# A change to a kernel

A Trainium2 kernel in Tile. Each change is traced through the code before it is run; then its result is given, and at the end why.

## The inputs

From the reference program:

~~~python
kernel_name = 'mk_seq_preln_d1_jaxref_r4_ae8c2d'
_drawn_inputs = setup_inputs
def setup_inputs(seed: int=0):
    np.random.seed(seed)
    _w = jnp.asarray
    def _L0_attn_setup():
        import jax, jax.numpy as jnp
        import numpy as np
        B, N, DIM, H = (2, 512, 256, 16)
        DH = DIM // H
        SCALE = DH ** (-0.5)
        def _rotary_emb(n, d, dtype):
            inv_freq = 1.0 / 10000.0 ** (jnp.arange(0, d, 2, dtype=jnp.float32) / d)
            freqs = jnp.outer(jnp.arange(n, dtype=jnp.float32), inv_freq)
            return jnp.concatenate([freqs, freqs], axis=-1).astype(dtype)
        def _rotate_half(x):
            x1, x2 = jnp.split(x, 2, axis=-1)
            return jnp.concatenate([-x2, x1], axis=-1)
        def _apply_rotary(freqs, t):
            return t * jnp.cos(freqs) + _rotate_half(t) * jnp.sin(freqs)
        key = jax.random.key(seed)
        ks = jax.random.split(key, 4)
        x = jax.random.normal(ks[0], (B, N, DIM), dtype=jnp.float32)
        Wq = jax.random.normal(ks[1], (DIM, DIM), dtype=jnp.float32) * DIM ** (-0.5)
        Wkv = jax.random.normal(ks[2], (DIM, DIM), dtype=jnp.float32) * DIM ** (-0.5)
        Wout = jax.random.normal(ks[3], (DIM, DIM), dtype=jnp.float32) * DIM ** (-0.5)
        bout = jnp.zeros((DIM,), dtype=jnp.float32)
        return {'x': x, 'Wq': Wq, 'Wkv': Wkv, 'Wout': Wout, 'bout': bout}
    _L0_attn_in = _L0_attn_setup()
    def _L0_ffn_setup():
        import jax, jax.numpy as jnp
        import numpy as np
        B, S, D = (4, 1024, 256)
        DD = 4 * D
        N_EXPERTS = 8
        CAPACITY = 1.0
        LN_EPS = 1e-05
        key = jax.random.key(seed)
        ks = jax.random.split(key, 8)
        s1 = 1.0 / np.sqrt(D)
        s2 = 1.0 / np.sqrt(DD)
        return {'x': jax.random.normal(ks[0], (B, S, D), jnp.float32), 'gate_w': jax.random.normal(ks[1], (N_EXPERTS, D), jnp.float32) * 0.02, 'ln_w': jnp.ones((D,), jnp.float32), 'ln_b': jnp.zeros((D,), jnp.float32), 'fc1s': jax.random.normal(ks[2], (N_EXPERTS, DD, D), jnp.float32) * s1, 'b1s': jax.random.normal(ks[3], (N_EXPERTS, DD), jnp.float32) * s1, 'fc2s': jax.random.normal(ks[4], (N_EXPERTS, D, DD), jnp.float32) * s2, 'b2s': jax.random.normal(ks[5], (N_EXPERTS, D), jnp.float32) * s2}
    _L0_ffn_in = _L0_ffn_setup()
    _d = {'L0_attn_x': _L0_attn_in['x'], 'L0_attn_Wq': _L0_attn_in['Wq'], 'L0_attn_Wkv': _L0_attn_in['Wkv'], 'L0_attn_Wout': _L0_attn_in['Wout'], 'L0_attn_bout': _L0_attn_in['bout'], 'L0_ffn_gate_w': _L0_ffn_in['gate_w'], 'L0_ffn_ln_w': _L0_ffn_in['ln_w'], 'L0_ffn_ln_b': _L0_ffn_in['ln_b'], 'L0_ffn_fc1s': _L0_ffn_in['fc1s'], 'L0_ffn_b1s': _L0_ffn_in['b1s'], 'L0_ffn_fc2s': _L0_ffn_in['fc2s'], 'L0_ffn_b2s': _L0_ffn_in['b2s']}
    _x0 = _d['L0_attn_x']
    _d['L0_attn_x'] = jax.random.normal(jax.random.fold_in(jax.random.key(seed), 1), (8, 1024, 256), dtype=_x0.dtype)
    del _x0
    return _d
def setup_inputs(seed=0):
    import zlib
    import numpy as np
    out = dict(_drawn_inputs(seed))
    spreads = {'L0_attn_bout': (0.0, 0.1), 'L0_ffn_ln_w': (1.0, 0.6), 'L0_ffn_ln_b': (0.0, 0.8)}
    factors = {'L0_ffn_b1s': 8.0, 'L0_ffn_b2s': 8.0}
    for name, (base, spread) in spreads.items():
        noise = np.random.default_rng([zlib.crc32(name.encode()), seed]).standard_normal(out[name].shape)
        drawn = base * np.exp(spread * noise) if base else spread * noise
        out[name] = jnp.asarray(drawn.astype(out[name].dtype))
    for name, factor in factors.items():
        out[name] = (out[name] * factor).astype(out[name].dtype)
    return out
~~~

## The kernel

This version passes the check below.

~~~python
from contextlib import ExitStack
import concourse.bass as bass
import concourse.tile as tile
from concourse import mybir
from concourse.masks import make_identity
from concourse._compat import with_exitstack
F32 = mybir.dt.float32
F32R = mybir.dt.float32r
BF16 = mybir.dt.bfloat16
I32 = mybir.dt.int32
AF = mybir.ActivationFunctionType
ALU = mybir.AluOpType
AX = mybir.AxisListType
PSUM = bass.MemoryType.PSUM
DRAM = bass.MemoryType.DRAM
P = 128
H = 16
DH = 16
HS = 32
EPS = 1e-5
@with_exitstack
def preln_attention_moe_kernel(
    ctx: ExitStack,
    tc: tile.TileContext,
    x: bass.AP,
    wq: bass.AP,
    wkv: bass.AP,
    wout: bass.AP,
    bout: bass.AP,
    gate_t: bass.AP,
    ln_w: bass.AP,
    ln_b: bass.AP,
    fc1_t: bass.AP,
    b1_t: bass.AP,
    fc2_t: bass.AP,
    b2: bass.AP,
    cos_t: bass.AP,
    sin_t: bass.AP,
    out: bass.AP,
):
    nc = tc.nc
    B, N, D = x.shape
    E = gate_t.shape[1]
    FF = fc1_t.shape[2]
    T = N // P
    DC = D // P
    FC = FF // P
    NT = B * T
    K = B * N // E
    KT = K // P
    ROW = D + E
    NG = H // 4
    QW = 512
    assert DC == 2 and T == 8 and N == 2 * QW and K % (4 * P) == 0 and KT <= 8
    const = ctx.enter_context(tc.tile_pool(name="const", bufs=1))
    dram = ctx.enter_context(tc.tile_pool(name="scratch", bufs=1, space=DRAM))
    rows_d = dram.tile([B * N, ROW], F32, name="rows_d")
    out_rows = out.rearrange("b n d -> (b n) d")
    ident = const.tile([P, P], F32, name="ident")
    make_identity(nc, ident)
    mhalf = const.tile([P, T], F32, name="mhalf")
    nc.gpsimd.memset(mhalf, -0.5)
    scores = const.tile([P, E, NT], F32, name="scores")
    with ExitStack() as actx:
        wts = actx.enter_context(tc.tile_pool(name="wts", bufs=1))
        side = actx.enter_context(tc.tile_pool(name="side", bufs=2))
        one = actx.enter_context(tc.tile_pool(name="one", bufs=1))
        kq = actx.enter_context(tc.tile_pool(name="kq", bufs=3))
        prob = actx.enter_context(tc.tile_pool(name="prob", bufs=6))
        small = actx.enter_context(tc.tile_pool(name="small", bufs=2))
        ps_e = actx.enter_context(tc.tile_pool(name="ps_e", bufs=2, space=PSUM))
        ps_m = actx.enter_context(tc.tile_pool(name="ps_m", bufs=4, space=PSUM))
        actx.enter_context(tc.manual_schedule())
        T2 = T // 2
        LEAD = 13
        xt_first = side.tile([P, T2, D], F32, tag="x", name="x_0_0")
        nc.sync.dma_start(xt_first, x[0, 0:QW, :].rearrange("(t p) d -> p t d", p=P))
        wqkv = wts.tile([P, DC, 2, D], F32, name="wqkv")
        nc.scalar.dma_start(wqkv[:, :, 0, :], wq.rearrange("(c p) d -> p c d", p=P))
        nc.scalar.dma_start(wqkv[:, :, 1, :], wkv.rearrange("(c p) d -> p c d", p=P))
        cos = wts.tile([P, T, DH // 2], F32, name="cos")
        nc.sync.dma_start(cos, cos_t.rearrange("(t p) d -> p t d", p=P))
        sin = wts.tile([P, T, 2, DH // 2], F32, name="sin")
        nc.sync.dma_start(
            sin.rearrange("p t a d -> p t (a d)"), sin_t.rearrange("(t p) d -> p t d", p=P)
        )
        wo = wts.tile([P, DC, D], F32, name="wo")
        gate = wts.tile([P, DC, HS], F32, name="gate")
        bo = wts.tile([P, D], F32, name="bo")
        VS = DH + 1
        v_bufs = []
        for i in range(2):
            t_ = wts.tile([P, T, H * VS + HS - VS], F32, name=f"v{i}")
            (nc.vector if i == 0 else nc.gpsimd).memset(t_, 1.0)
            v_bufs.append(t_)
        blank = wts.tile([P, 2, QW], F32, name="blank")
        nc.vector.memset(blank, 0.0)
        top_bufs = []
        for i in range(2):
            t_ = wts.tile([P, 2, QW], F32R, name=f"top{i}")
            nc.vector.tensor_copy(t_, blank)
            top_bufs.append(t_)
        ones_f = wts.tile([P, P], F32, name="ones_f")
        nc.vector.memset(ones_f, 1.0)
        ones_r = wts.tile([P, P], F32R, name="ones_r")
        nc.vector.tensor_copy(ones_r, ones_f)
        def load_late_weights():
            nc.sync.dma_start(wo, wout.rearrange("(c p) d -> p c d", p=P))
            nc.gpsimd.memset(gate, 0.0)
            nc.sync.dma_start(gate[:, :, 0:E], gate_t.rearrange("(c p) e -> p c e", p=P))
            nc.sync.dma_start(bo, bout.to_broadcast([P, D]))
        halves, outs, grp = {}, {}, {}
        class Task:
            def __init__(self, gen, after=None):
                self.gen, self.after, self.ready, self.kind = gen, after, -(10**6), "s"
            def advance(self, now):
                got = next(self.gen, None)
                if got is None:
                    self.kind = None
                    if self.after is not None:
                        self.after()
                elif isinstance(got, int):
                    self.ready, self.kind = now + got, "s"
                else:
                    self.kind = got
        def row_stats(src, tag):
            mv = small.tile([P, T2, 2], F32, tag=f"mv_{tag}", name=f"mv_{tag}")
            for t in range(T2):
                if t % 2 == 0:
                    yield "s"
                st = small.tile([P, nc.vector.BN_STATS_DIM], F32, tag="bnst", name="bnst", bufs=4)
                nc.vector.bn_stats(st, src[:, t, :])
                nc.vector.bn_aggr(mv[:, t, :], st)
            ve = small.tile([P, T2], F32, tag=f"ve_{tag}", name=f"ve_{tag}")
            nc.gpsimd.tensor_scalar(ve, mv[:, :, 1], EPS, None, ALU.add)
            rstd = small.tile([P, T2], F32, tag=f"rs_{tag}", name=f"rs_{tag}")
            nc.gpsimd.tensor_tensor(rstd, ve, mhalf[:, 0:T2], ALU.pow)
            return mv, rstd
        def scaled(eng, dst, src, stats):
            mv, rstd = stats
            for t in range(T2):
                eng.tensor_scalar(
                    dst[:, t, :], src[:, t, :], mv[:, t, 0:1], rstd[:, t : t + 1],
                    ALU.subtract, ALU.mult,
                )
        def transposed(src):
            pt = ps_m.tile([P, QW], F32, tag="m", name="ps_t")
            for t in range(T2):
                nc.tensor.transpose(pt[:, t * P : (t + 1) * P], src(t), ident)
            return pt
        def rotate(b, t, pp, qk):
            hd = DH // 2
            first = b == 0
            eng = nc.vector if first else nc.gpsimd
            if first:
                pe = side.tile([P, 2 * D], F32, tag="pe", name="pe")
                raw = pp
            else:
                pe = side.tile([P, 2 * D], F32, tag="pe", name="pe")
                nc.scalar.copy(pe, pp)
                raw = pe
            v4 = raw.rearrange("p (h a d) -> p h a d", a=2, d=hd)
            u = side.tile([P, 2 * H, DH], F32, tag="u", name="u")
            for a in range(2):
                s3 = sin[:, t, a, :].unsqueeze(1).to_broadcast([P, 2 * H, hd])
                eng.tensor_tensor(u[:, :, a * hd : (a + 1) * hd], v4[:, :, 1 - a, :], s3, ALU.mult)
            c4 = cos[:, t, :].unsqueeze(1).unsqueeze(1).to_broadcast([P, 2 * H, 2, hd])
            eng.tensor_tensor(pe.rearrange("p (h a d) -> p h a d", a=2, d=hd), v4, c4, ALU.mult)
            nc.gpsimd.tensor_tensor(
                qk.rearrange("p a d -> p (a d)"), pe, u.rearrange("p h d -> p (h d)"), ALU.add
            )
            kd = v_bufs[b % 2][:, t, 0 : H * VS].rearrange("p (h d) -> p h d", d=VS)[:, :, 0:DH]
            nc.gpsimd.tensor_copy(kd, qk[:, 1, :].rearrange("p (h d) -> p h d", d=DH))
        def split_halves(b, hf, c, s, pt):
            q_d, k_d = halves[b]
            hi = side.tile([P, QW], F32R, tag="hi", name="hi")
            lo = side.tile([P, QW], F32R, tag="lo", name="lo")
            if b == 0:
                nc.scalar.copy(hi, pt)
                nc.vector.tensor_tensor(lo, pt, hi.bitcast(F32), ALU.subtract)
            else:
                full = side.tile([P, QW], F32, tag="full", name="full")
                nc.scalar.copy(full, pt)
                nc.gpsimd.tensor_copy(hi, full)
                nc.gpsimd.tensor_tensor(lo, full, hi.bitcast(F32), ALU.subtract)
            rows = slice(c * P, (c + 1) * P)
            for part, src_t in enumerate((hi, lo)):
                if s == 0:
                    dst = q_d[hf, rows, 2 * part : 2 * part + 2, :]
                else:
                    dst = k_d[rows, part::2, hf * QW : (hf + 1) * QW]
                nc.sync.dma_start(dst, src_t.bitcast(F32).unsqueeze(1).to_broadcast([P, 2, QW]))
        def load_x(b, hf):
            xt = side.tile([P, T2, D], F32, tag="x", name=f"x_{b}_{hf}")
            nc.sync.dma_start(
                xt, x[b, hf * QW : (hf + 1) * QW, :].rearrange("(t p) d -> p t d", p=P)
            )
            return xt
        def prologue(b):
            q_d = dram.tile([2, D, 4, QW], F32, tag="q_d", name=f"q_d{b}", bufs=2)
            k_d = dram.tile([D, 4, N], F32, tag="k_d", name=f"k_d{b}", bufs=2)
            halves[b] = (q_d, k_d)
            if b == 0:
                xts = [xt_first, load_x(b, 1)]
            else:
                xts = [load_x(b, hf) for hf in range(2)]
                yield 2
            qks = []
            for hf in range(2):
                stats = yield from row_stats(xts[hf], "a")
                xn = one.tile([P, T2, D], F32, tag="n", name=f"xn_{b}_{hf}")
                scaled(nc.vector if b == 0 else nc.gpsimd, xn, xts[hf], stats)
                yield 3
                yield "x"
                xnT = one.tile([P, DC, QW], F32, tag="T", name=f"xnT_{b}_{hf}")
                for c in range(DC):
                    pt = transposed(lambda t: xn[:, t, c * P : (c + 1) * P])
                    nc.scalar.copy(xnT[:, c, :], pt)
                qk = side.tile([P, T2, 2, D], F32, tag="qk", name=f"qk_{b}_{hf}")
                qks.append(qk)
                for j in range(T2):
                    yield "x"
                    pp = ps_m.tile([P, QW], F32, tag="m", name="ps_p")
                    for c in range(DC):
                        nc.tensor.matmul(
                            pp,
                            lhsT=xnT[:, c, j * P : (j + 1) * P],
                            rhs=wqkv[:, c].rearrange("p a d -> p (a d)"),
                            start=(c == 0),
                            stop=(c == DC - 1),
                        )
                    rotate(b, T2 * hf + j, pp, qk[:, j])
            for hf in range(2):
                if hf == 1:
                    yield 2
                for c in range(DC):
                    yield "x"
                    for s in range(2):
                        pt = transposed(lambda j: qks[hf][:, j, s, c * P : (c + 1) * P])
                        split_halves(b, hf, c, s, pt)
        def load_keys(i):
            b, g = divmod(i, NG)
            k = kq.tile([P, 2, N], F32R, tag="k", name=f"k_{i}")
            for pair in range(2):
                d0 = DH * (4 * g + 2 * pair)
                nc.sync.dma_start(
                    k.bitcast(F32)[:, pair, :],
                    halves[b][1][d0 : d0 + 2 * DH].rearrange("d j n -> (d j) n"),
                )
            grp[i] = {"k": k, "q": []}
        def load_queries(i, hf):
            b, g = divmod(i, NG)
            q = kq.tile([P, 2, QW], F32R, tag="q", name=f"q_{i}_{hf}", bufs=4)
            for pair in range(2):
                d0 = DH * (4 * g + 2 * pair)
                nc.sync.dma_start(
                    q.bitcast(F32)[:, pair, :],
                    halves[b][0][hf, d0 : d0 + 2 * DH].rearrange("d j n -> (d j) n"),
                )
            grp[i]["q"].append(q)
        def row_max(i, step, h):
            t, kh = divmod(step, 2)
            k, q = grp[i]["k"], grp[i]["q"][t // T2]
            if step % T == 0 and h == 0:
                grp[i]["nm"] = small.tile([P, 2, 4, T2], F32, tag="nm", name="nm")
            pt = ps_m.tile([P, QW], F32, tag="m", name="ps_x")
            r, j = 64 * (h % 2), t % T2
            nc.tensor.matmul(
                pt,
                lhsT=q[r : r + 64, h // 2, j * P : (j + 1) * P],
                rhs=k[r : r + 64, h // 2, kh * QW : (kh + 1) * QW],
                start=True,
                stop=True,
            )
            nc.vector.tensor_reduce(
                grp[i]["nm"][:, kh, h, j : j + 1], pt, AX.X, ALU.max, negate=True
            )
        def lay_max(i, hf):
            nm = grp[i]["nm"]
            both = small.tile([P, 4, T2], F32, tag="both", name="both")
            nc.vector.tensor_tensor(both, nm[:, 0], nm[:, 1], ALU.min)
            parts = small.tile([P, 4, 2, T2], F32R, tag="parts", name="parts")
            nc.vector.tensor_copy(parts[:, :, 0, :], both)
            nc.vector.tensor_tensor(
                parts[:, :, 1, :], both, parts[:, :, 0, :].bitcast(F32), ALU.subtract
            )
            yield "y"
            pt = ps_m.tile([P, QW], F32, tag="m", name="ps_l")
            nc.tensor.transpose(
                pt[0 : 8 * T2, 0:P],
                parts.bitcast(F32).rearrange("p h s t -> p (h s t)"),
                ident,
            )
            rows = small.tile([8 * T2, P], F32, tag="mrows", name="mrows")
            nc.scalar.copy(rows, pt[0 : 8 * T2, 0:P])
            top = top_bufs[hf]
            for h in range(4):
                for part in range(2):
                    r = 64 * (h % 2) + part
                    nc.sync.dma_start(
                        top.bitcast(F32)[r : r + 1, h // 2, :],
                        rows[T2 * (2 * h + part) : T2 * (2 * h + part + 1), :],
                    )
        def score_pass(i, half, kt, h, last, pt):
            k, q = grp[i]["k"], grp[i]["q"][half]
            r, pair = 64 * (h % 2), h // 2
            nc.tensor.matmul(
                pt[:, h % 2, :],
                lhsT=ones_r[r : r + 64, :]
                if last
                else k[r : r + 64, pair, kt * P : (kt + 1) * P],
                rhs=(top_bufs[half] if last else q)[r : r + 64, pair, :],
                start=not last,
                stop=last,
            )
        def step_pair(pair, max_job, exp_job):
            e0, e1 = 2 * pair, 2 * pair + 1
            if exp_job is None:
                for h in (e0, e1):
                    row_max(*max_job, h)
                return None
            pt = ps_e.tile([P, 2, QW], F32, tag="e", name="ps_s")
            if max_job is not None:
                row_max(*max_job, e0)
            score_pass(*exp_job, e1, False, pt)
            score_pass(*exp_job, e0, False, pt)
            score_pass(*exp_job, e1, True, pt)
            score_pass(*exp_job, e0, True, pt)
            e = prob.tile([P, 2, QW], F32, tag="e", name="e")
            nc.scalar.activation(
                e.rearrange("p h q -> p (h q)"),
                pt.rearrange("p h q -> p (h q)"),
                AF.Exp,
                scale=DH**-0.5,
            )
            if max_job is not None:
                row_max(*max_job, e1)
            return e
        def weigh_values(i, half, chunk):
            b, g = divmod(i, NG)
            pa = ps_m.tile([P, QW], F32, tag="m", name="ps_av")
            for n, (kt, es) in enumerate(chunk):
                for h in range(4):
                    c = VS * (4 * g + h)
                    nc.tensor.matmul(
                        pa[HS * h : HS * (h + 1), :],
                        lhsT=v_bufs[b % 2][:, kt, c : c + HS],
                        rhs=es[h // 2][:, h % 2, :],
                        start=(n == 0),
                        stop=(n == len(chunk) - 1),
                    )
            if chunk[0][0] == 0:
                grp[i]["av"] = small.tile([P, QW], F32, tag="av", name="av")
                nc.scalar.copy(grp[i]["av"], pa)
            else:
                av = grp[i]["av"]
                part = small.tile([P, QW], F32, tag="avp", name="avp", bufs=3)
                nc.scalar.copy(part, pa)
                nc.gpsimd.tensor_tensor(av, av, part, ALU.add)
                if chunk[-1][0] == T - 1:
                    urgent.append(Task(divide(i, half, av)))
        def divide(i, half, av):
            b, g = divmod(i, NG)
            yield 2
            yield "x"
            pt = ps_m.tile([P, T2, 4, HS], F32, tag="m", name="ps_d")
            for t in range(T2):
                nc.tensor.transpose(
                    pt[:, t].rearrange("p h d -> p (h d)"), av[:, t * P : (t + 1) * P], ident
                )
            if b not in outs:
                outs[b] = side.tile([P, T, D], F32, tag="ao", name=f"ao_{b}")
            rden = small.tile([P, T2, 4, 1], F32, tag="rden", name="rden")
            nc.vector.reciprocal(rden, pt[:, :, :, DH : DH + 1])
            dst = outs[b][:, T2 * half : T2 * (half + 1), 4 * g * DH : 4 * (g + 1) * DH]
            nc.vector.tensor_tensor(
                dst.rearrange("p t (h d) -> p t h d", h=4),
                pt[:, :, :, 0:DH],
                rden.to_broadcast([P, T2, 4, DH]),
                ALU.mult,
            )
            finished[(i, half)] = True
        finished = {}
        def epilogue(b, hf):
            ao = outs[b]
            tok = slice(hf * QW, (hf + 1) * QW)
            xt = one.tile([P, T2, D], F32, tag="xr", name=f"xr_{b}_{hf}")
            nc.sync.dma_start(xt, x[b, tok, :].rearrange("(t p) d -> p t d", p=P))
            nc.gpsimd.tensor_tensor(
                xt, xt, bo.unsqueeze(1).to_broadcast([P, T2, D]), ALU.add
            )
            yield "x"
            aoT = one.tile([P, DC, QW], F32, tag="aoT", name=f"aoT_{b}_{hf}")
            for c in range(DC):
                pt = transposed(lambda t: ao[:, T2 * hf + t, c * P : (c + 1) * P])
                nc.scalar.copy(aoT[:, c, :], pt)
            for t2 in range(T2 // 2):
                yield "x"
                po = ps_m.tile([P, 2, D], F32, tag="m", name="ps_o")
                for j in range(2):
                    t = 2 * t2 + j
                    for c in range(DC):
                        nc.tensor.matmul(
                            po[:, j, :],
                            lhsT=aoT[:, c, t * P : (t + 1) * P],
                            rhs=wo[:, c, :],
                            start=(c == 0),
                            stop=(c == DC - 1),
                        )
                sl = xt[:, 2 * t2 : 2 * t2 + 2, :]
                nc.vector.tensor_tensor(sl, po, sl, ALU.add)
            stats = yield from row_stats(xt, "b")
            xf = one.tile([P, T2, D], F32, tag="xf", name=f"xf_{b}_{hf}")
            scaled(nc.gpsimd, xf, xt, stats)
            nc.gpsimd.tensor_tensor(xt, xt, xf, ALU.add)
            nc.sync.dma_start(out[b, tok, :].rearrange("(t p) d -> p t d", p=P), xt)
            yield 2
            stats = yield from row_stats(xf, "c")
            rows = side.tile([P, T2, ROW], F32, tag="rows", name=f"rows_{b}_{hf}")
            scaled(nc.gpsimd, rows[:, :, 0:D], xf, stats)
            yield "x"
            xfT = one.tile([P, DC, QW], F32, tag="aoT", name=f"xfT_{b}_{hf}")
            for c in range(DC):
                pt = transposed(lambda t: xf[:, t, c * P : (c + 1) * P])
                nc.scalar.copy(xfT[:, c, :], pt)
            yield "y"
            pg = ps_m.tile([P, QW], F32, tag="m", name="ps_g")
            for c in range(DC):
                for t in range(T2):
                    nc.tensor.matmul(
                        pg[HS * t : HS * (t + 1), 0:P],
                        lhsT=gate[:, c, :],
                        rhs=xfT[:, c, t * P : (t + 1) * P],
                        start=(c == 0),
                        stop=(c == DC - 1),
                    )
            lg = small.tile([P, P], F32, tag="lg", name="lg")
            nc.scalar.copy(lg, pg[:, 0:P])
            yield "y"
            pl = ps_m.tile([P, QW], F32, tag="m", name="ps_gt")
            nc.tensor.transpose(pl[:, 0:P], lg, ident)
            pl = pl[:, 0:P].rearrange("p (t e) -> p t e", t=T2)[:, :, 0:E]
            lm = small.tile([P, T2], F32, tag="lm", name="lm")
            nc.vector.tensor_reduce(lm, pl, AX.X, ALU.max)
            z = small.tile([P, T2, E], F32, tag="z", name="z")
            nc.vector.tensor_tensor(
                z, pl, lm.unsqueeze(2).to_broadcast([P, T2, E]), ALU.subtract
            )
            nc.scalar.activation(z, z, AF.Exp)
            yield "s"
            sm = small.tile([P, T2], F32, tag="sm", name="sm")
            nc.vector.tensor_reduce(sm, z, AX.X, ALU.add)
            rs = small.tile([P, T2], F32, tag="rsm", name="rsm")
            nc.vector.reciprocal(rs, sm)
            sc = rows[:, :, D:ROW]
            nc.vector.tensor_tensor(sc, z, rs.unsqueeze(2).to_broadcast([P, T2, E]), ALU.mult)
            t0 = b * T + hf * T2
            nc.gpsimd.tensor_copy(scores[:, :, t0 : t0 + T2].rearrange("p e t -> p t e"), sc)
            nc.sync.dma_start(
                rows_d[t0 * P : (t0 + T2) * P, :].rearrange("(t p) d -> p t d", p=P), rows
            )
        urgent, starts, ends = [], [], []
        n_steps = B * NG * 2 * T
        ready = {}
        def run_pieces(s, heavy, light=True):
            for tasks in (urgent, starts, ends):
                first = tasks is not urgent
                for task in list(tasks)[: 1 if first else None]:
                    if task.ready > s or task.kind == "x" and heavy < 1:
                        continue
                    if task.kind == "y" and not light:
                        continue
                    if task.kind == "x":
                        heavy -= 1
                    task.advance(s)
                    if task.kind is None:
                        tasks.remove(task)
        def finish(tasks):
            while tasks:
                task = tasks[0]
                task.advance(0)
                if task.kind is None:
                    tasks.remove(task)
        def mark_ready(b):
            def mark():
                ready[b] = True
            return mark
        loads = []
        for i in range(B * NG):
            loads.append((16 * (i - 2) if i > 2 else -(10**6), i // NG, load_keys, (i,)))
            for hf in range(2):
                n = 2 * i + hf
                loads.append((8 * (n - 3) if n > 3 else -(10**6), i // NG, load_queries, (i, hf)))
        def run_loads(s):
            while loads and loads[0][0] <= s and ready.get(loads[0][1]):
                _, _, fn, args = loads.pop(0)
                fn(*args)
        starts.append(Task(prologue(0), mark_ready(0)))
        finish(starts)
        run_loads(-(10**6))
        load_late_weights()
        before = []
        for s in range(-LEAD, n_steps + 1):
            i, step = divmod(s, 2 * T)
            b, g = divmod(i, NG)
            half, kt = divmod(step, T)
            m = s + LEAD
            mi, mstep = divmod(m, 2 * T)
            with_max, with_exp = m < n_steps, 0 <= s < n_steps
            if with_max and mstep == 0 and mi % NG == 0 and not ready.get(mi // NG):
                finish(starts)
            if s >= 0 and g == 0 and step == 0 and b + 1 < B:
                starts.append(Task(prologue(b + 1), mark_ready(b + 1)))
                while len(ends) > 2:
                    finish(ends[:1])
                    ends.pop(0)
            run_loads(s)
            if with_exp or with_max:
                es = []
                for pair in range(2):
                    es.append(
                        step_pair(
                            pair,
                            (mi, mstep) if with_max else None,
                            (i, half, kt) if with_exp else None,
                        )
                    )
                if with_exp:
                    if s % 2 == 0 and before:
                        weigh_values(*before[0][:2], [c[2] for c in before])
                        before = []
                    before.append((i, half, (kt, es)))
            elif before:
                weigh_values(*before[0][:2], [c[2] for c in before])
            if with_max and mstep % T == T - 1:
                task = Task(lay_max(mi, mstep // T))
                urgent.append(task)
                task.advance(s)
            odd = s % 2 == 1 or not with_max or not with_exp
            run_pieces(s, 1 if odd else 0, odd)
            for hf in range(2):
                if s >= 0 and b < B and finished.pop((NG * b + NG - 1, hf), None):
                    ends.append(Task(epilogue(b, hf)))
                if b > 0 and finished.pop((NG * b - 1, hf), None):
                    ends.append(Task(epilogue(b - 1, hf)))
        finish(urgent)
        for hf in range(2):
            if finished.pop((NG * B - 1, hf), None):
                ends.append(Task(epilogue(B - 1, hf)))
        finish(ends)
    wpool = ctx.enter_context(tc.tile_pool(name="wpool", bufs=2))
    sel = ctx.enter_context(tc.tile_pool(name="sel", bufs=1))
    it = ctx.enter_context(tc.tile_pool(name="it", bufs=2))
    act = ctx.enter_context(tc.tile_pool(name="act", bufs=2))
    hot = ctx.enter_context(tc.tile_pool(name="hot", bufs=2))
    weights = {}
    def load_weights(e):
        w1 = wpool.tile([P, DC, FF], F32, tag="w1", name=f"w1_{e}")
        nc.sync.dma_start(w1, fc1_t[e].rearrange("(c p) f -> p c f", p=P))
        w2 = wpool.tile([P, FC, D], F32, tag="w2", name=f"w2_{e}")
        nc.sync.dma_start(w2, fc2_t[e].rearrange("(c p) d -> p c d", p=P))
        weights[e] = (w1, w2)
    load_weights(0)
    lnw = sel.tile([P, DC], F32, name="lnw")
    nc.scalar.dma_start(lnw, ln_w)
    lnb = sel.tile([P, DC], F32, name="lnb")
    nc.scalar.dma_start(lnb, ln_b)
    b1 = sel.tile([P, E * FC], F32, name="b1")
    nc.scalar.dma_start(b1, b1_t)
    b2b = sel.tile([P, E, D], F32, name="b2b")
    nc.scalar.dma_start(
        b2b.rearrange("p e d -> p (e d)"),
        b2.rearrange("e d -> (e d)").unsqueeze(0).to_broadcast([P, E * D]),
    )
    ones = sel.tile([P, P], F32, name="ones")
    nc.gpsimd.memset(ones, 1.0)
    earlier = sel.tile([P, P], F32, name="earlier")
    nc.gpsimd.affine_select(
        out=earlier, in_=ones, compare_op=ALU.is_gt, fill=0.0, base=0,
        pattern=[[1, P]], channel_multiplier=-1,
    )
    carry = sel.tile([P, 2 * E, NT], F32, name="carry")
    nc.gpsimd.memset(carry, 1.0)
    nc.gpsimd.memset(carry[:, :, 0:1], 0.0)
    lane_i = sel.tile([P, P], I32, name="lane_i")
    nc.gpsimd.iota(lane_i, pattern=[[1, P]], base=0, channel_multiplier=0)
    lane = sel.tile([P, P], BF16, name="lane")
    nc.vector.tensor_copy(lane, lane_i)
    part_i = sel.tile([P, 1], I32, name="part_i")
    nc.gpsimd.iota(part_i, pattern=[[0, 1]], base=0, channel_multiplier=1)
    part = sel.tile([P, 1], F32, name="part")
    nc.vector.tensor_copy(part, part_i)
    with tc.tile_pool(name="ps_sel", bufs=2, space=PSUM) as ps_sel:
        thr = sel.tile([P, E], I32, name="thr")
        nc.vector.memset(thr, 0)
        for bit in range(29, -1, -1):
            cand = it.tile([P, E], I32, tag="cand", name="cand")
            nc.vector.tensor_scalar(cand, thr, 1 << bit, None, ALU.bitwise_or)
            ge = it.tile([P, E, NT], F32, tag="ge", name="ge")
            nc.vector.tensor_tensor(
                ge, scores, cand.bitcast(F32).unsqueeze(2).to_broadcast([P, E, NT]), ALU.is_ge
            )
            cnt = it.tile([P, E], F32, tag="cnt", name="cnt")
            nc.vector.tensor_reduce(cnt, ge, AX.X, ALU.add)
            tot = ps_sel.tile([P, E], F32, tag="tot", name="tot")
            nc.tensor.matmul(tot, lhsT=ones, rhs=cnt, start=True, stop=True)
            keep = it.tile([P, E], I32, tag="keep", name="keep")
            nc.vector.tensor_scalar(
                keep, tot, float(K) - 0.5, float(1 << bit), ALU.is_ge, ALU.mult
            )
            nc.vector.tensor_tensor(thr, thr, keep, ALU.bitwise_or)
        above = sel.tile([P, 2, E, NT], F32, name="above")
        thr_b = thr.bitcast(F32).unsqueeze(2).to_broadcast([P, E, NT])
        nc.vector.tensor_tensor(above[:, 0], scores, thr_b, ALU.is_gt)
        nc.vector.tensor_tensor(above[:, 1], scores, thr_b, ALU.is_equal)
        per_tile = ps_sel.tile([P, 2, E * NT], F32, tag="cum", name="per_tile")
        in_tile = ps_sel.tile([P, 2, E * NT], F32, tag="cum", name="in_tile")
        for s in range(2):
            src = above[:, s].rearrange("p e t -> p (e t)")
            nc.tensor.matmul(per_tile[:, s, :], lhsT=ones, rhs=src, start=True, stop=True)
            nc.tensor.matmul(in_tile[:, s, :], lhsT=earlier, rhs=src, start=True, stop=True)
        pertile = sel.tile([P, 2 * E, NT], F32, name="pertile")
        nc.scalar.copy(
            pertile.rearrange("p r t -> p (r t)"), per_tile.rearrange("p s c -> p (s c)")
        )
        upto = sel.tile([P, 2 * E, NT], F32, name="upto")
        nc.vector.tensor_tensor_scan(
            upto.rearrange("p r t -> p (r t)"),
            carry.rearrange("p r t -> p (r t)"),
            pertile.rearrange("p r t -> p (r t)"),
            0.0,
            ALU.mult,
            ALU.add,
        )
        rank = sel.tile([P, 2 * E, NT], F32, name="rank")
        nc.vector.tensor_tensor(rank, upto, pertile, ALU.subtract)
        rank_f = rank.rearrange("p r t -> p (r t)")
        nc.vector.tensor_tensor(
            rank_f, in_tile.rearrange("p s c -> p (s c)"), rank_f, ALU.add
        )
    n_above = upto[:, 0:E, NT - 1 : NT].to_broadcast([P, E, NT])
    tie_rank = sel.tile([P, E, NT], F32, name="tie_rank")
    nc.vector.tensor_tensor(tie_rank, rank[:, E : 2 * E, :], n_above, ALU.add)
    in_k = sel.tile([P, E, NT], F32, name="in_k")
    nc.vector.tensor_scalar(in_k, tie_rank, float(K) - 0.5, None, ALU.is_lt)
    nc.vector.tensor_tensor(above[:, 1], above[:, 1], in_k, ALU.mult)
    FAR = 64.0 * P
    place = sel.tile([P, E, NT], F32, name="place")
    nc.vector.tensor_scalar(place, rank[:, 0:E, :], FAR, None, ALU.subtract)
    nc.vector.tensor_tensor(place, place, above[:, 0], ALU.mult)
    nc.vector.tensor_scalar(tie_rank, tie_rank, FAR, None, ALU.subtract)
    nc.vector.tensor_tensor(tie_rank, tie_rank, above[:, 1], ALU.mult)
    nc.vector.tensor_tensor(place, place, tie_rank, ALU.add)
    place_i = sel.tile([P, E, NT], I32, name="place_i")
    nc.vector.tensor_scalar(place_i, place, FAR, None, ALU.add)
    part_of = sel.tile([P, 2, E, NT], I32, name="part_of")
    nc.vector.tensor_scalar(part_of[:, 0], place_i, 127, None, ALU.bitwise_and)
    nc.vector.tensor_scalar(part_of[:, 1], place_i, 7, None, ALU.logical_shift_right)
    split = sel.tile([P, 2, E, NT], BF16, name="split")
    nc.vector.tensor_copy(split, part_of)
    ps_t = ctx.enter_context(tc.tile_pool(name="ps_t", bufs=1, space=PSUM))
    ps_h = ctx.enter_context(tc.tile_pool(name="ps_h", bufs=3, space=PSUM))
    ps_o = ctx.enter_context(tc.tile_pool(name="ps_o", bufs=2, space=PSUM))
    ps_i = ctx.enter_context(tc.tile_pool(name="ps_i", bufs=1, space=PSUM))
    def token_list(e):
        low = hot.tile([P, NT, P], BF16, tag="low", name=f"low_{e}")
        nc.vector.tensor_tensor(
            low,
            split[:, 0, e, :].unsqueeze(2).to_broadcast([P, NT, P]),
            lane.unsqueeze(1).to_broadcast([P, NT, P]),
            ALU.is_equal,
        )
        high = hot.tile([P, NT, KT], BF16, tag="high", name=f"high_{e}")
        nc.vector.tensor_tensor(
            high,
            split[:, 1, e, :].unsqueeze(2).to_broadcast([P, NT, KT]),
            lane[:, 0:KT].unsqueeze(1).to_broadcast([P, NT, KT]),
            ALU.is_equal,
        )
        ids = hot.tile([P, NT, 2, KT], BF16, tag="ids", name=f"ids_{e}")
        nc.vector.tensor_scalar(ids[:, :, 0, :], high, part, None, ALU.mult)
        nc.vector.tensor_tensor(
            ids[:, :, 1, :],
            high,
            lane[:, 0:NT].unsqueeze(2).to_broadcast([P, NT, KT]),
            ALU.mult,
        )
        pi = ps_i.tile([P, 2, KT], F32, tag="pi", name="ps_i")
        for t in range(NT):
            nc.tensor.matmul(
                pi.rearrange("p a k -> p (a k)"),
                lhsT=low[:, t, :],
                rhs=ids[:, t].rearrange("p a k -> p (a k)"),
                start=(t == 0),
                stop=(t == NT - 1),
            )
        base = it.tile([P, KT], F32, tag="base", name="base")
        nc.vector.tensor_scalar(base, pi[:, 1, :], float(P), None, ALU.mult)
        idx = it.tile([P, KT], I32, tag="idx", name=f"idx_{e}", bufs=3)
        nc.vector.tensor_tensor(idx, pi[:, 0, :], base, ALU.add)
        return idx
    def gather(e, idx, half):
        g = act.tile([P, 4, ROW], F32, tag="g", name=f"g_{e}_{half}")
        for j in range(4):
            t = 4 * half + j
            nc.gpsimd.indirect_dma_start(
                out=g[:, j, :],
                out_offset=None,
                in_=rows_d[:, :],
                in_offset=bass.IndirectOffsetOnAxis(ap=idx[:, t : t + 1], axis=0),
            )
        return g
    def expert(e, idx, half, g):
        w1, w2 = weights[e]
        pt = ps_t.tile([P, DC, 4, P], F32, tag="pt", name="ps_y")
        for c in range(DC):
            for j in range(4):
                nc.tensor.transpose(pt[:, c, j, :], g[:, j, c * P : (c + 1) * P], ident)
        yT = act.tile([P, DC, 512], F32, tag="yT", name=f"yT_{e}_{half}")
        for c in range(DC):
            nc.vector.tensor_scalar(
                yT[:, c, :],
                pt[:, c].rearrange("p j q -> p (j q)"),
                lnw[:, c : c + 1],
                lnb[:, c : c + 1],
                ALU.mult,
                ALU.add,
            )
        hT = act.tile([P, FC, 512], F32, tag="hT", name=f"hT_{e}_{half}")
        for f in range(FC):
            ph = ps_h.tile([P, 512], F32, tag="ph", name="ps_h")
            for c in range(DC):
                nc.tensor.matmul(
                    ph,
                    lhsT=w1[:, c, f * P : (f + 1) * P],
                    rhs=yT[:, c, :],
                    start=(c == 0),
                    stop=(c == DC - 1),
                )
            nc.scalar.activation(
                hT[:, f, :], ph, AF.Gelu_apprx_tanh, bias=b1[:, e * FC + f : e * FC + f + 1]
            )
        for j in range(4):
            t = 4 * half + j
            po = ps_o.tile([P, D], F32, tag="po", name="ps_o")
            for f in range(FC):
                nc.tensor.matmul(
                    po,
                    lhsT=hT[:, f, j * P : (j + 1) * P],
                    rhs=w2[:, f, :],
                    start=(f == 0),
                    stop=(f == FC - 1),
                )
            o = act.tile([P, D], F32, tag="o", name="o", bufs=4)
            nc.vector.tensor_tensor(o, po, b2b[:, e, :], ALU.add)
            nc.vector.tensor_scalar(o, o, g[:, j, D + e : D + e + 1], None, ALU.mult)
            nc.gpsimd.indirect_dma_start(
                out=out_rows[:, :],
                out_offset=bass.IndirectOffsetOnAxis(ap=idx[:, t : t + 1], axis=0),
                in_=o,
                in_offset=None,
                compute_op=ALU.add,
            )
    n_half = KT // 4
    jobs = [(e, half) for e in range(E) for half in range(n_half)]
    lists = {0: token_list(0)}
    gathered = gather(0, lists[0], 0)
    for n, (e, half) in enumerate(jobs):
        if half == 0 and e + 1 < E:
            load_weights(e + 1)
            lists[e + 1] = token_list(e + 1)
        now = gathered
        if n + 1 < len(jobs):
            e2, half2 = jobs[n + 1]
            gathered = gather(e2, lists[e2], half2)
        expert(e, lists[e], half, now)
def _rotary_tables(n, d):
    import numpy as np
    power = (np.arange(0, d, 2, dtype=np.float32) / np.float32(d)).astype(np.float64)
    inv = np.float32(1.0) / np.power(10000.0, power).astype(np.float32)
    freq = np.outer(np.arange(n, dtype=np.float32), inv).astype(np.float32).astype(np.float64)
    cos, sin = np.cos(freq).astype(np.float32), np.sin(freq).astype(np.float32)
    return cos, np.concatenate([-sin, sin], axis=1)
def kernel(**inputs):
    import numpy as np
    import concourse.bacc as bacc
    from concourse.bass_utils import run_bass_kernel_spmd
    a = {k: np.asarray(v) for k, v in inputs.items()}
    x = a["L0_attn_x"]
    d = x.shape[2]
    n_exp, ff = a["L0_ffn_b1s"].shape
    cos, sin = _rotary_tables(x.shape[1], DH)
    arrays = {
        "x": x,
        "wq": a["L0_attn_Wq"],
        "wkv": a["L0_attn_Wkv"],
        "wout": a["L0_attn_Wout"],
        "bout": a["L0_attn_bout"].reshape(1, d),
        "gate_t": a["L0_ffn_gate_w"].T,
        "ln_w": a["L0_ffn_ln_w"].reshape(d // P, P).T,
        "ln_b": a["L0_ffn_ln_b"].reshape(d // P, P).T,
        "fc1_t": a["L0_ffn_fc1s"].transpose(0, 2, 1),
        "b1_t": a["L0_ffn_b1s"].reshape(n_exp * ff // P, P).T,
        "fc2_t": a["L0_ffn_fc2s"].transpose(0, 2, 1),
        "b2": a["L0_ffn_b2s"],
        "cos_t": cos,
        "sin_t": sin,
    }
    arrays = {f"in_{k}": np.ascontiguousarray(v) for k, v in arrays.items()}
    nc = bacc.Bacc("TRN2", target_bir_lowering=False, num_devices=1)
    args = [
        nc.dram_tensor(k, v.shape, mybir.dt.from_np(v.dtype), kind="ExternalInput").ap()
        for k, v in arrays.items()
    ]
    args.append(nc.dram_tensor("out_0", x.shape, F32, kind="ExternalOutput").ap())
    with tile.TileContext(nc) as tc:
        preln_attention_moe_kernel(tc, *args)
    r = run_bass_kernel_spmd(nc, [arrays], core_ids=[0])
    return r.results[0]["out_0"]
~~~

## The check

Each version is built for the chip and then run in the instruction-level simulator with its race detector on. The run must end, and the outputs must be finite and agree with the reference within bounds. A version can fail by a data race, a semaphore race, a deadlock, NaN or inf, wrong values, a read of memory that it has not written, or a refusal by the build. The simulator fills memory that was never written with NaN and refuses most reads of bytes that still belong to an earlier tile. Tile gives a tile its slot at its first write; tiles of one tag take their slots in the order in which the code first writes them, while other ready work may be reordered; a deadlock over slots is found when the kernel is built.

## Change 1, to the kernel above

~~~diff
--- before.py
+++ after.py
@@ -93,7 +93,7 @@
             t_ = wts.tile([P, T, H * VS + HS - VS], F32, name=f"v{i}")
             (nc.vector if i == 0 else nc.gpsimd).memset(t_, 1.0)
             v_bufs.append(t_)
-        blank = wts.tile([P, 2, QW], F32, name="blank")
+        blank = prob.tile([P, 2, QW], F32, tag="e", name="blank")
         nc.vector.memset(blank, 0.0)
         top_bufs = []
         for i in range(2):
@@ -119,6 +119,8 @@
                     self.kind = None
                     if self.after is not None:
                         self.after()
+                elif isinstance(got, tuple):
+                    self.ready, self.kind = got[0], "s"
                 elif isinstance(got, int):
                     self.ready, self.kind = now + got, "s"
                 else:
@@ -205,20 +207,30 @@
             else:
                 xts = [load_x(b, hf) for hf in range(2)]
                 yield 2
-            qks = []
+            qks, xns = [], []
+            def normalised(hf):
+                stats = yield from row_stats(xts[hf], "a")
+                xn = side.tile([P, T2, D], F32, tag="n", name=f"xn_{b}_{hf}")
+                scaled(nc.vector if b == 0 else nc.gpsimd, xn, xts[hf], stats)
+                xns.append(xn)
+            yield from normalised(0)
+            yield 3
             for hf in range(2):
-                stats = yield from row_stats(xts[hf], "a")
-                xn = one.tile([P, T2, D], F32, tag="n", name=f"xn_{b}_{hf}")
-                scaled(nc.vector if b == 0 else nc.gpsimd, xn, xts[hf], stats)
-                yield 3
                 yield "x"
                 xnT = one.tile([P, DC, QW], F32, tag="T", name=f"xnT_{b}_{hf}")
                 for c in range(DC):
-                    pt = transposed(lambda t: xn[:, t, c * P : (c + 1) * P])
+                    pt = transposed(lambda t: xns[hf][:, t, c * P : (c + 1) * P])
                     nc.scalar.copy(xnT[:, c, :], pt)
                 qk = side.tile([P, T2, 2, D], F32, tag="qk", name=f"qk_{b}_{hf}")
                 qks.append(qk)
+                if hf == 0:
+                    yield (2 * T * NG * (b - 1) + 1,)
+                other = normalised(1) if hf == 0 else None
                 for j in range(T2):
+                    if other is not None:
+                        kind = next(other, None)
+                        if kind is not None:
+                            yield kind
                     yield "x"
                     pp = ps_m.tile([P, QW], F32, tag="m", name="ps_p")
                     for c in range(DC):
@@ -509,8 +521,11 @@
             with_max, with_exp = m < n_steps, 0 <= s < n_steps
             if with_max and mstep == 0 and mi % NG == 0 and not ready.get(mi // NG):
                 finish(starts)
-            if s >= 0 and g == 0 and step == 0 and b + 1 < B:
-                starts.append(Task(prologue(b + 1), mark_ready(b + 1)))
+            if s == 0 or s > 0 and g == NG - 1 and step == T:
+                nb = b + 1 + (s > 0)
+                if nb < B:
+                    starts.append(Task(prologue(nb), mark_ready(nb)))
+            if s > 0 and g == 0 and step == 0:
                 while len(ends) > 2:
                     finish(ends[:1])
                     ends.pop(0)
~~~

### Trace

1. Hunks.
- Hunk 1: `blank` moves from `wts` to tag "e" of `prob` (6 slots, [P,2,QW] F32).
- Hunk 2: a tuple yield sets an absolute `ready`.
- Hunk 3: `xn` moves from `one` to `side` tag "n" (2 slots); `normalised(1)` is interleaved in the j loop of hf 0; a tuple yield precedes that loop.
- Hunk 4: `prologue(nb)` starts at s == 0 for batch 1, and at g == 3, step == 8 of batch b for batch b+2.

2. `blank`. Written by `nc.vector.memset(blank, 0.0)`, read by the two `tensor_copy(t_, blank)`, then free. Its shape equals that of `e`. It takes one slot before any `e` is written and its readers need nothing later. No cycle.

3. Space. `wts` loses 4096 B per partition. Tag "n" was 4·256·4 = 4096 B once and is now 8192 B. `prob` is unchanged. Net zero.

4. Does `normalised(1)` finish? `row_stats` yields at t = 0 and t = 2. j=0: `next` allocates `mv`, yields "s". j=1: t=0, t=1 run, yields "s". j=2: t=2, t=3, `ve`, `rstd`, `scaled`, `xns.append(xn)`, and `next` returns None. j=3: None again. So `xns[1]` is written before hf 1 transposes it. The lambda uses `hf` and `c` at once inside `transposed`. Tags `mv_a`, `rs_a` have 2 slots, and half 0's are read before half 1 begins.

5. Launch times. Precedence gives `s == 0 or (s > 0 and g == 3 and step == 8)`. The second holds at s = 64b+56. s=0 gives nb=1; s=56 gives nb=2; s=376 (b=5) gives nb=7; s=440 gives nb=8, refused by `nb < B`. Batches 1 to 7 each start once.

6. The tuple gate. For prologue(p), `ready` = 64(p−1)+1. `rotate` writes `v_bufs[p % 2]`, last read by batch p−2. That batch's last exps, at s = 64(p−1)−2 and 64(p−1)−1, are consumed by `weigh_values` at the even step 64(p−1), before `run_pieces`. `task.ready > s` holds the task until 64(p−1)+1, so all reads are traced before the first write to `kd`. For p=0, `finish` ignores `ready`, and nothing has read `v_bufs` yet.

7. Can `finish(starts)` override the gate? It runs at m = 64·mi_b, that is s = 64p−13, on tasks in `starts`. Prologue(p+1) is appended at 64(p−1)+56 = 64p−8, five steps later. So at the forced finish only prologue(p) is present, long past its gate. `run_pieces` advances only the first of `starts`, and prologue(p) is gone by 64p−13.

8. Pace of prologue(2), from s=56. s56: loads, ready 58. s58: `row_stats` yields "s". s59: second "s". s60: `scaled`, `yield 3`, ready 63. s63: yields "x". s65 (odd, heavy 1, unless `urgent` takes it): transposes into `xnT`, tuple sets ready 65. `rotate` first runs after two more advances. The gate is met with margin here.

9. Slots in trace order, given the early start.
- "x" (2): `x_p_0`, `x_p_1` need the slots of `x_{p-1}_*`, whose last readers (`scaled`) were traced before 64(p−1)−13.
- "n" (2): `xn_p_0` reuses the slot of `xn_{p-1}_0`, read by transposes already traced.
- "T" (1): `xnT_p_1` is written after all eight projection matmuls on `xnT_p_0`.
- "qk" (2): first written in `rotate`, after prologue(p−1) ended.
- `xts[1]` stays live until j=2 and only two x tiles exist. Each wait points to an earlier traced instruction.

10. DRAM tags `q_d`, `k_d`, bufs=2. The `tile()` call now comes at s=56 for batch 2, but the first write, in `split_halves`, comes after s=65. Batch 0's last loads: `load_keys(3)` is due at 16·(3−2) = 16, the last `load_queries` (n=7) at 8·4 = 32. Batch p−2 in general ends its loads at 8·(8(p−2)+7−3) = 64(p−2)+32, before the write. `halves` is keyed by batch, so `halves[b]` of running batches is untouched.

11. Does a faster prologue release loads earlier than the `kq` slots allow? `run_loads` needs both `loads[0][0] <= s` and `ready`. Keys for i=4 are due at s=32. Tag "k" has 3 slots: k_4 needs the slot of k_1, last read in `score_pass` at s = 31. `run_loads(32)` follows that. Queries n=8 are due at 40; with 4 slots this needs n=4 (i=2, half 0), read at s = 32..39, finished by 40. The thresholds are therefore safe for any value of `ready`. List order puts keys i before its queries, with times 16(i−2), 16i−24, 16i−16, nondecreasing across i. `row_max` for mi=4 starts at m=64, s=51; `run_loads` has by then given `grp[4]` its keys and both query tiles (n=9 due at 48).

12. The `ends` loop. The condition is now `s > 0 and g == 0 and step == 0`, which adds s=448 (b=7) and s=512 (b=8) and drops s=0, where `ends` is empty. The body runs only for more than 2 entries. Epilogues of batch b are appended near 64b+58 and 64b+66 at the earliest. At s = 64(b+1) the list holds at most epilogue(b,0) plus leftovers of batch b−1. Each epilogue has about 13 advances, four of them heavy and three "y". Two need eight heavy slots out of 32 odd steps; `divide` takes 8 per batch, the prologue 2+8+4 = 14. The total is 30 of 32, and the count does not grow with the change; the prologue's first heavy piece shifts earlier, and "y" pieces use no heavy count. Should the body run, `finish(ends[:1])` completes the task and `pop(0)` removes it.

13. Is `outs` tag "ao" (2 slots) affected? `ao_b` is first written in `divide` near 64b+11 and needs `ao_{b-2}` released by the `aoT` transposes of epilogue(b−2,1), its first heavy piece. That epilogue is appended near 64(b−1)+3, over 64 steps earlier. Prologue(b) holds priority over `ends` for 14 heavy slots from 64(b−1)+1 and ends near 64(b−1)+40; the epilogues then get the remaining odd steps. Epilogue(b−2,0) needs 4, then the fifth is the `aoT` read of half 1. Slots from 64(b−1)+1 to 64b+9: about 37 odd steps, minus 9 divides, 14 and up to 4 prologue pieces, leave about 10. Five suffice.

14. PSUM tag "m": every new-order use (`transposed`, `pp`) is written and read within one advance, so no bank is held over a yield. The added vector work (`bn_stats`, `bn_aggr`) has one SBUF input each, and the GpSimd `scaled` touches SBUF only. For b=0, `scaled` on VectorE sits between `rotate` calls and reads only `mv`, `rstd`, `xts[1]`, all written earlier.

15. Weighing. No fault was found that is certain. The riskiest new access is the write of `kd` into `v_bufs[b % 2]` by a prologue started during batch b−2; `yield (2 * T * NG * (b - 1) + 1,)` closes it, with `finish(starts)` falling five steps before the next append. A slot deadlock from shifted piece timing is the remaining possibility, and steps 9 to 13 found every wait pointing backwards. The version is expected to pass.

Verdict before the run: it passes the check (chance of passing: 85 in 100).

### Result

The version deadlocked.

~~~text
DeadlockException: Deadlock detected!
Tile ao_4_11847 (needed by I-11850, InstTensorTensor from kernel.py::388) is waiting for a slot of tag 'ao' of pool 'side' (bufs=2); all of that tag's slots are held by ao_2_6401, ao_3_9087.
Tile ps_x_11886 (needed by I-11887, InstMatmult from kernel.py::280) is waiting for a slot of tag 'm' of pool 'ps_m' (bufs=4); all of that tag's slots are held by ps_d_11842, ps_x_11864, ps_x_11873, ps_x_11877.
Tile q_18_1_12016 (needed by I-12017, InstDMACopy from kernel.py::268) is waiting for a slot of tag 'q' of pool 'kq' (bufs=4); all of that tag's slots are held by q_16_1_10639, q_17_0_10952, q_17_1_11347, q_18_0_11695.
If the tiles on a line above must be live at the same time, raise bufs= for their tag or give some of them another tag.
  line 831, in kernel: with tile.TileContext(nc) as tc:
~~~

## Trying a fix

`ao_4` finds both "ao" slots held by `ao_2` and `ao_3`; the "m" and "q" lines follow from that stall. Step 13 budgets free odd steps over the whole batch. Recounted, the launch at `g == NG - 1 and step == T` lets `prologue(5)` take every odd step from 257 to 287 that `divide` leaves, so no heavy piece of `ends` runs before 289. At 256 `ends` holds epilogues (2,0), (2,1), (3,0). `len(ends) > 2` finishes only the first, leaving (2,1) before its `aoT` transposes, while `divide` writes `ao_4` at 267. With two "ao" slots and `ao_b` first written at 64b+11, a repair must trace every read of `ao_{b-2}` by 64b+10. A bound of one does so: only epilogue (b-1,0) may remain at 64b, since (b-1,1) is appended at 64b+3. The early launch stays.

~~~diff
--- before.py
+++ after.py
@@ -527,5 +527,5 @@
                     starts.append(Task(prologue(nb), mark_ready(nb)))
             if s > 0 and g == 0 and step == 0:
-                while len(ends) > 2:
+                while len(ends) > 1:
                     finish(ends[:1])
                     ends.pop(0)
~~~

At each 64b both epilogues of batch b-2 are finished, so `ao_b` at 64b+11 waits only on reads already traced. No tile is added and space is unchanged. The risk is a burst of epilogue pieces before step 64b; each writes and reads its "m" tile within one advance, and the tags of `one` are used serially. The prologue ends near 64b+39, before the forced finish at 64b+51. A second hidden slot fault is possible but none was found. Chance of passing: 88 in 100.

The patched version passed the check.

The pass confirms that the backlog in `ends` held `ao_{b-2}`; the patched version was not run on a chip. The patch cures the fault and keeps the early launch. It finishes a whole epilogue where only the `aoT` reads of (b-2,1) had to come early, so it gives up some interleaving of those pieces with the score steps at 64b. Starting each prologue later is another place to mend, at the cost of part of the change. That repair was not run.

## Why change 1 failed

The code decides the case: there is one "x" piece per odd step, served in the order `urgent`, `starts`, `ends`, and only `ends[0]` advances. In the earlier kernel the prologue began at 64b and left offsets 1, 5 and 7 free before batch b wrote `ao` at 64b+11, so the head of `ends` could still run there. The build yields no program.

On a chip. The build stops while the instructions are being ordered, so no program exists and nothing reaches a chip.

The trace in hindsight. Step 13 asked the right question and closed it wrongly: "Epilogue(b−2,0) needs 4, then the fifth is the `aoT` read of half 1" and "Five suffice." By a hand count, its ten free steps are right. It assumed an empty queue ahead and that every free step is usable.

`list(tasks)[: 1 if first else None]` advances one piece of one epilogue per step. While the head is in an "s", `yield 2` or "y" piece, a free heavy step can go unused. For b=4, epilogue(1,1) still takes 225 and 233, and (2,0) takes 241, 245, 247 and 255. Steps 237, 239, 249 and 253 go unused by heavy pieces, so (2,1) gets none in time. Stepping `ends` through four batches would have shown this.

Step 12 compared totals ("30 of 32") rather than placement, and missed that the guard leaves (2,1) queued; the patched version changes only that bound. Step 12 also miscounted: an epilogue has two "y" pieces, not three. Step 15's claim that every wait points backwards was therefore false.

To carry over. When a change moves pieces in a hand-written issue schedule with priorities, step the lowest-priority queue through several batches, carrying its backlog. Check that each tag's releasing read is traced before the first write that needs the slot; total slot counts do not show this.
